# A change to a kernel

A Trainium2 kernel in raw Bass. Each change is traced through the code before it is run; then its result is given, and at the end why.

## The inputs

The reference program's inputs, by name, type and shape:

~~~text
L0_attn_x: float32 [2, 512, 256]
L0_attn_Wq: float32 [3, 256, 256]
L0_attn_Wk: float32 [3, 256, 256]
L0_attn_Wv: float32 [3, 256, 256]
L0_attn_fc_w: float32 [256, 256]
L0_attn_fc_b: float32 [256]
L0_ffn_W_up: float32 [1024, 256]
L0_ffn_W_gate: float32 [1024, 256]
L0_ffn_W_down: float32 [256, 1024]
L1_attn_W_Q: float32 [16, 256, 128]
L1_attn_W_K: float32 [16, 256, 128]
L1_attn_W_V: float32 [16, 256, 128]
L1_attn_W_O: float32 [16, 128, 256]
L1_attn_b_Q: float32 [16, 128]
L1_attn_b_K: float32 [16, 128]
L1_attn_b_V: float32 [16, 128]
L1_attn_b_O: float32 [256]
L1_ffn_weight: float32 [256, 256]
L1_ffn_bias: float32 [256]
~~~

## The kernel

This version passes the check below. Parts that the changes do not touch are left out, as marked.

~~~python
from contextlib import ExitStack
import concourse.bass as bass
from concourse import mybir
F32 = mybir.dt.float32
F32R = mybir.dt.float32r
BF16 = mybir.dt.bfloat16
ALU = mybir.AluOpType
ACT = mybir.ActivationFunctionType
AX = mybir.AxisListType
RADD = bass.bass_isa.ReduceOp.add
P = 128
D = 256
KD = D // P
HALVES = 2
SEQ = 512
CT = SEQ // P
TILES = HALVES * CT
EPS = 1e-5
H0 = 3
DE = 1024
ECH = DE // P
FFN_STEPS = HALVES * ECH
H1 = 16
DH = 128
PAIRS = H1 // 2
WINDOWS = 2 * H1
QSCALE = float(1.0 / (DH ** 0.5))
MASKED = -1e30
W_COLS = KD * 2 * DH
PACK = 4 * W_COLS + 6
QMAX = 127.0
QMIN = -128.0
ROUND = 1.5 * 2.0 ** 23
def build(nc, x, wq0, wk0, wv0, fcT, fcb, wupT, wgateT, wdownT, pack1, bo1, qw, qb, out):
    ctx = ExitStack()
    with ctx:
        def sb(name, shape, dt=F32, where=ctx):
            return where.enter_context(nc.sbuf_tensor(name, shape, dt))
        def sem(name):
            return ctx.enter_context(nc.semaphore(name))
        X = sb("X", [P, TILES, D])
        XN = sb("XN", [P, CT, D])
        XT_hi = sb("XT_hi", [P, KD, HALVES * SEQ], F32R)
        XT_lo = sb("XT_lo", [P, KD, HALVES * SEQ], F32R)
        ident = sb("ident", [P, P])
        ident_b = sb("ident_b", [P, P], BF16)
        ones = sb("ones", [P, P])
        causal = sb("causal", [P, P], BF16)
        neg_half = sb("neg_half", [P, CT])
        fcb_bc = sb("fcb_bc", [P, D])
        bo_bc = sb("bo_bc", [P, D])
        qb_bc = sb("qb_bc", [P, D])
        ws_bc = sb("ws_bc", [P, D])
        wqT = sb("wqT", [P, KD, D], BF16)
        ln_st = sb("ln_st", [P, CT, 6])
        ln_mv = sb("ln_mv", [P, CT, 2])
        ln_ve = sb("ln_ve", [P, CT])
        ln_rs = sb("ln_rs", [P, CT])
        T_up = sb("T_up", [P, KD, DE], F32R)
        T_gate = sb("T_gate", [P, KD, DE], F32R)
        T_down = sb("T_down", [P, ECH, D], F32R)
        w_abs = sb("w_abs", [P, 3])
        w_sum = sb("w_sum", [P, 3])
        tscale = sb("tscale", [P, 3])
        thalf = sb("thalf", [P, 3])
        tnhalf = sb("tnhalf", [P, 3])
# ... lines 67 to 100 left out
        SIL = sb("SIL", [P, 3, SEQ])
        HID = sb("HID", [P, 3, SEQ])
# ... lines 103 to 107 left out
        K_lo = sb("K_lo", [P, 2, SEQ], F32R)
        V_hi = sb("V_hi", [P, TILES, 2 * DH], F32R)
        V_lo = sb("V_lo", [P, TILES, 2 * DH], F32R)
        PR = sb("PR", [P, CT, SEQ])
        PT_hi = sb("PT_hi", [P, CT, SEQ], F32R)
# ... lines 113 to 115 left out
        nmax1 = sb("nmax1", [P, CT])
        sum1 = sb("sum1", [P, CT])
        rec1 = sb("rec1", [P, CT])
        xam = sb("xam", [P, CT])
        xs = sb("xs", [P, CT])
        xinv = sb("xinv", [P, CT])
        XQ1 = sb("XQ1", [P, CT, D])
        XQ2 = sb("XQ2", [P, CT, D])
        XQ_b = sb("XQ_b", [P, CT, D], BF16)
        XQT = sb("XQT", [P, CT, KD, P], BF16)
        Yq = sb("Yq", [P, CT, D])
        OUT = sb("OUT", [P, TILES, D])
        bank = [ctx.enter_context(nc.psum_tensor(f"bank{i}", [P, 512], F32)) for i in range(8)]
        ld_x = [sem(f"ld_x{b}") for b in range(HALVES)]
        ld_qk0, ld_v0, ld_bias, ld_qw = sem("ld_qk0"), sem("ld_v0"), sem("ld_bias"), sem("ld_qw")
        ld_w = [sem(f"ld_w{i}") for i in range(3)]
        ld_pack = sem("ld_pack")
        st_out = sem("st_out")
        pool_step, consts = sem("pool_step"), sem("consts")
        ln_stats, ln_aggr, ln_var = sem("ln_stats"), sem("ln_aggr"), sem("ln_var")
        ln_rstd, ln_norm = sem("ln_rstd"), sem("ln_norm")
        xt_psum, xt_hi, xt_lo = sem("xt_psum"), sem("xt_hi"), sem("xt_lo")
        x_biased, x_added = sem("x_biased"), sem("x_added")
        qw_step, qw_diag = sem("qw_step"), sem("qw_diag")
        pj0_psum, pj0_hi, pj0_done = sem("pj0_psum"), sem("pj0_hi"), sem("pj0_done")
        s0_psum, s0_max, s0_exp = sem("s0_psum"), sem("s0_max"), sem("s0_exp")
        e0_hi, e0_lo, r0 = sem("e0_hi"), sem("e0_lo"), sem("r0")
        o0_psum = sem("o0_psum")
        t_abs, t_sum, t_step, t_neg, t_ready = (sem(n) for n in ("t_abs", "t_sum", "t_step", "t_neg", "t_ready"))
        up_psum, gate_psum, silu_done, prod_done = (sem(n) for n in ("up_psum", "gate_psum", "silu_done", "prod_done"))
        hid_hi, hid_lo, down_done = sem("hid_hi"), sem("hid_lo"), sem("down_done")
        wa_hi, wa_dve, wa_pool = sem("wa_hi"), sem("wa_dve"), sem("wa_pool")
        wb_dve, wb_pool = sem("wb_dve"), sem("wb_pool")
        pj_psum, pj_hi, pj_lo = sem("pj_psum"), sem("pj_hi"), sem("pj_lo")
        s_psum, s_max, s_exp, s_rec, p_norm = (sem(n) for n in ("s_psum", "s_max", "s_exp", "s_rec", "p_norm"))
        t_psum, pt_hi, t_free = sem("t_psum"), sem("pt_hi"), sem("t_free")
        z_psum, z_hi, z_free = sem("z_psum"), sem("z_hi"), sem("z_free")
        o_psum, o_free = sem("o_psum"), sem("o_free")
        q_step, q_ready, qt_psum, qt_done, y_psum, y_scaled, y_done = (
            sem(n) for n in ("q_step", "q_ready", "qt_psum", "qt_done", "y_psum", "y_scaled", "y_done"))
        block = ctx.enter_context(nc.Block())
        LN_BANKS = {0: (0, 1), 1: (6, 7), 2: (0, 1), 3: (0, 1), 4: (0, 1), 5: (4, 5)}
        GF_USES = 2 * H0
        WS_USE, WQT_USE = GF_USES, GF_USES + 1
        def y_use(s, j):
            return GF_USES + 2 + (j if s == 0 else 2 + 6 * (s - 1) + CT + j)
        def v_use(s, m):
            return GF_USES + 4 + 6 * s + m
        def pj0_bank(use):
            return bank[3 + use % 3]
        def q_bank(t):
            return bank[3 * (t % 2)][:].bitcast(BF16)
        def split_mm(pe, dst, a_hi, a_lo, b_hi, b_lo, first, last, share=False):
            pe.matmul(dst, a_hi, b_hi, start=first, stop=False, skip_group_check=share)
            pe.matmul(dst, a_hi, b_lo, start=False, stop=False, skip_group_check=share)
            return pe.matmul(dst, a_lo, b_hi, start=False, stop=last, skip_group_check=share)
        def half_cols(b, c=0, n=CT):
            return slice(b * SEQ + c * P, b * SEQ + (c + n) * P)
        @block.sync
        def _(sp):
            sp.dma_start(X[:, 0:CT, :], x[0].rearrange("(c p) d -> p c d", p=P)).then_inc(ld_x[0], 16)
            sp.dma_start(X[:, CT:TILES, :], x[1].rearrange("(c p) d -> p c d", p=P)).then_inc(ld_x[1], 16)
            sp.dma_start(Wv_sb[:], wv0.rearrange("h (k p) e -> p (h k) e", p=P)).then_inc(ld_v0, 16)
            sp.dma_start(fcT_sb[:], fcT.rearrange("(k p) o -> p k o", p=P)).then_inc(ld_v0, 16)
            for i, w in enumerate((wupT, wgateT)):
                sp.dma_start(wraw[:, i, :].rearrange("p (k e) -> p k e", k=KD),
                             w.rearrange("(k p) e -> p k e", p=P)).then_inc(ld_w[i], 16)
            sp.dma_start(wraw[:, 2, :].rearrange("p (k d) -> p k d", k=ECH),
                         wdownT.rearrange("(k p) d -> p k d", p=P)).then_inc(ld_w[2], 16)
            sp.dma_start(stage[:], pack1[0]).then_inc(ld_pack, 16)
            with sp.Fori(1, PAIRS) as p:
                sp.wait_ge(wb_dve, p)
                sp.wait_ge(wb_pool, p)
                sp.dma_start(stage[:], pack1[p]).then_inc(ld_pack, 16)
            for b in range(HALVES):
                for c in range(CT):
                    t = CT * b + c
                    sp.wait_ge(y_done, t + 1)
                    sp.dma_start(out[b, c * P:(c + 1) * P, :], OUT[:, t, :]).then_inc(st_out, 16)
            sp.wait_ge(st_out, 16 * TILES)
        @block.tensor
        def _(pe):
            def layernorm_turn(k):
                b = k % 2
                b0, b1 = LN_BANKS[k]
                for c in range(CT):
                    pe.wait_ge(ln_norm, CT * k + c + 1)
                    for j, bk in enumerate((b0, b1)):
                        mm = pe.transpose(bank[bk][:, c * P:(c + 1) * P], XN[:, c, j * P:(j + 1) * P], ident[:])
                mm.then_inc(xt_psum, 1)
            pe.wait_ge(consts, 1)
            for g in range(GF_USES):
                h = g % H0
                pe.wait_ge(*((ld_qk0, 32) if g < H0 else (ld_v0, 32)))
                if g >= 3:
                    pe.wait_ge(pj0_done, g - 2)
# ... lines 212 to 235 left out
            def project_y(s):
                b, h = divmod(s, H0)
                pe.wait_ge(xt_lo, 2 * (b + 1))
                for j in range(KD):
                    use = y_use(s, j)
                    pe.wait_ge(pj0_done, use - 2)
                    for k in range(KD):
                        mm = split_mm(pe, pj0_bank(use)[:], GF_hi[:, h, k, j * P:(j + 1) * P],
                                      GF_lo[:, h, k, j * P:(j + 1) * P], XT_hi[:, k, half_cols(b)],
                                      XT_lo[:, k, half_cols(b)], k == 0, k == KD - 1)
                    mm.then_inc(pj0_psum, 1)
            def scores0(s, m):
                b, h = divmod(s, H0)
                i = CT * s + m
                if i >= 3:
                    pe.wait_ge(s0_exp, i - 2)
                for k in range(KD):
                    mm = split_mm(pe, bank[i % 3][:], XT_hi[:, k, half_cols(b, m, 1)], XT_lo[:, k, half_cols(b, m, 1)],
                                  Y_hi[:, k, :], Y_lo[:, k, :], k == 0, k == KD - 1)
                mm.then_inc(s0_psum, 1)
            def values0(s, m):
                b, h = divmod(s, H0)
                use = v_use(s, m)
                pe.wait_ge(pj0_done, use - 2)
                for k in range(KD):
                    mm = split_mm(pe, pj0_bank(use)[:, 0:D], XT_hi[:, k, half_cols(b, m, 1)],
                                  XT_lo[:, k, half_cols(b, m, 1)], GF_hi[:, H0 + h, k, :], GF_lo[:, H0 + h, k, :],
                                  k == 0, k == KD - 1)
                mm.then_inc(pj0_psum, 1)
# ... lines 265 to 307 left out
            def down(q):
                b, e = divmod(q, ECH)
                pe.wait_ge(hid_lo, q + 1)
                if e == 0:
                    pe.wait_ge(x_added, CT * (HALVES + b))
                for c in range(CT):
                    dst = bank[6 + c // 2][:, (c % 2) * D:(c % 2 + 1) * D]
                    pe.matmul(dst, HID_hi[:, q % 3, c * P:(c + 1) * P], T_down[:, e, :],
                              start=(e == 0 and c % 2 == 0), stop=False, skip_group_check=True)
                    mm = pe.matmul(dst, HID_lo[:, q % 3, c * P:(c + 1) * P], T_down[:, e, :],
                                   start=False, stop=(e == ECH - 1), skip_group_check=True)
                mm.then_inc(down_done, 1)
            layernorm_turn(2)
# ... lines 321 to 329 left out
            for q in range(FFN_STEPS - 2, FFN_STEPS):
                down(q)
                if q == FFN_STEPS - 2:
                    layernorm_turn(4)
            def project_qk(w, ww, which):
                b, h = divmod(ww % 4, 2)
                use3 = 3 * ww + which
                pe.wait_ge(pj_lo, 3 * w + which - 1)
                for k in range(KD):
                    cols = slice(h * DH, (h + 1) * DH)
                    mm = split_mm(pe, bank[use3 % 2][:], W_hi[:, which, k, cols], W_lo[:, which, k, cols],
                                  XT_hi[:, k, half_cols(b)], XT_lo[:, k, half_cols(b)], k == 0, k == KD - 1)
                mm.then_inc(pj_psum, 1)
            def project_v(w, ww):
                b, part = divmod(ww % 4, 2)
                use3 = 3 * ww + 2
                pe.wait_ge(pj_lo, 3 * w + 1)
                for i in range(2):
                    c = 2 * part + i
                    for k in range(KD):
                        mm = split_mm(pe, bank[use3 % 2][:, i * 2 * DH:(i + 1) * 2 * DH],
                                      XT_hi[:, k, half_cols(b, c, 1)], XT_lo[:, k, half_cols(b, c, 1)],
                                      W_hi[:, 2, k, :], W_lo[:, 2, k, :], k == 0, k == KD - 1)
                mm.then_inc(pj_psum, 1)
            def scores(w, ww, c):
                slot = ww % 2
                if c == 0:
                    pe.wait_ge(pj_lo, 3 * w + 2)
                if not (isinstance(w, int) and w == 0 and c < 2):
                    pe.wait_ge(s_exp, 4 * w + c - 1)
                n = max((c + 1) * P, 2 * P)
                dst = bank[2 + c % 2]
                cols = slice(c * P, (c + 1) * P)
                pe.matmul(dst[:, 0:n], Q_hi[:, slot, cols], K_hi[:, slot, 0:n], start=True, stop=False)
                pe.matmul(dst[:, cols], ident_b[:], causal[:], start=False, stop=False, skip_group_check=True)
                pe.matmul(dst[:, 0:n], Q_hi[:, slot, cols], K_lo[:, slot, 0:n], start=False, stop=False)
                pe.matmul(dst[:, 0:n], Q_lo[:, slot, cols], K_hi[:, slot, 0:n], start=False,
                          stop=True).then_inc(s_psum, 1)
            def turn(w, c):
                pe.wait_ge(p_norm, 4 * w + c + 1)
                pe.wait_ge(t_free, 4 * w + c + 1)
                for j in range(c + 1):
                    mm = pe.transpose(bank[4 + c % 2][:, j * P:(j + 1) * P], PR[:, c, j * P:(j + 1) * P], ident[:])
                mm.then_inc(t_psum, 1)
            def attend(w, ww, p):
                b, h = divmod(ww, 2)
                pe.wait_ge(t_free, 4 * w + 6)
                pe.wait_ge(z_free, w + 1)
                if h == 0:
                    pe.wait_ge(pj_lo, 12 * p + 6 * (b + 1))
                for j in range(CT):
                    q0 = min(j * P, SEQ - 2 * P)
                    v = (slice(None), CT * b + j, slice(h * DH, (h + 1) * DH))
                    mm = split_mm(pe, bank[6][:, q0:SEQ], V_hi[v], V_lo[v], PT_hi[:, j, q0:SEQ], PT_lo[:, j, q0:SEQ],
                                  j == 0, j == CT - 1, share=True)
                mm.then_inc(z_psum, 1)
            def project_out(p, b):
                pe.wait_ge(wb_dve, p + 1)
                pe.wait_ge(wb_pool, p + 1)
                pe.wait_ge(z_free, 4 * p + 2 * b + 3)
                for r in range(2):
                    pe.wait_ge(o_free, 4 * p + 2 * b + r + 1)
                    for i in range(2):
                        cols = slice((2 * r + i) * P, (2 * r + i + 1) * P)
                        for h in range(2):
                            mm = split_mm(pe, bank[7][:, i * D:(i + 1) * D], Z_hi[:, h, cols], Z_lo[:, h, cols],
                                          WO_hi[:, h, :], WO_lo[:, h, :], h == 0, h == 1)
                    mm.then_inc(o_psum, 1)
            def pair(p, last):
                for ww in range(4):
                    w = 4 * p + ww
                    ahead = not (last and ww >= 2)
                    for c in range(CT):
                        turn(w, c)
                        if not (last and ww == 3):
                            scores(w + 1, ww + 1, c)
                    if ahead:
                        if ww == 2:
                            pe.wait_ge(wa_dve, p + 2)
                            pe.wait_ge(wa_pool, p + 2)
                        project_qk(w + 2, ww + 2, 0)
                    attend(w, ww, p)
                    if ahead:
                        project_qk(w + 2, ww + 2, 1)
                        project_v(w + 2, ww + 2)
                    if ww % 2 == 1:
                        project_out(p, ww // 2)
                    if last and ww == 3:
                        int8_linear(0)
            def int8_linear(b):
                for c in range(CT):
                    t = CT * b + c
                    pe.wait_ge(q_ready, t + 1)
                    if t >= 2:
                        pe.wait_ge(qt_done, t - 1)
                    turned = q_bank(t)
                    for k in range(KD):
                        mm = pe.transpose(turned[:, k * P:(k + 1) * P],
                                          XQ_b[:, c, k * P:(k + 1) * P], ident_b[:])
                    mm.then_inc(qt_psum, 1)
                for c in range(CT):
                    t = CT * b + c
                    pe.wait_ge(qt_done, t + 1)
                    if t >= 2:
                        pe.wait_ge(y_scaled, t - 1)
                    for k in range(KD):
                        mm = pe.matmul(bank[1 + t % 2][:, 0:D], XQT[:, c, k, :], wqT[:, k, :],
                                       start=(k == 0), stop=(k == KD - 1))
                    mm.then_inc(y_psum, 1)
            pe.wait_ge(wa_dve, 1)
            pe.wait_ge(wa_pool, 1)
            pe.wait_ge(xt_lo, 10)
            for w in range(2):
                for which in range(2):
                    use = 3 * w + which
                    if use < 2:
# ... lines 446 to 450 left out
                        mm.then_inc(pj_psum, 1)
                    else:
                        project_qk(w, w, which)
                project_v(w, w)
            pe.wait_ge(gate_psum, FFN_STEPS)
            pe.wait_ge(prod_done, FFN_STEPS)
# ... lines 457 to 460 left out
            with pe.Fori(0, PAIRS - 1) as p:
                pair(p, False)
            pair(PAIRS - 1, True)
            int8_linear(1)
        @block.scalar
        def _(act):
# ... lines 467 to 469 left out
            for dst, row in ((fcb_bc, fcb), (bo_bc, bo1), (qb_bc, qb)):
                act.dma_start(dst[:], row.rearrange("(a d) -> a d", a=1).to_broadcast([P, D])).then_inc(ld_bias, 16)
            def layernorm_hi(k):
                b = k % 2
                act.wait_ge(xt_psum, k + 1)
                for j, bk in enumerate(LN_BANKS[k]):
                    act.copy(XT_hi[:, j, half_cols(b)], bank[bk][:]).then_inc(xt_hi, 1)
            for g in range(GF_USES):
                act.wait_ge(pj0_psum, g + 1)
                act.mul(GF_hi[:, g, :, :].rearrange("p k e -> p (k e)"), pj0_bank(g)[:],
                        1.0 / D ** 0.5 if g < H0 else 1.0 / H0).then_inc(pj0_hi, 1)
            layernorm_hi(0)
            layernorm_hi(1)
            def y_hi(s):
                for j in range(KD):
                    use = y_use(s, j)
                    act.wait_ge(pj0_psum, use + 1)
                    act.copy(Y_hi[:, j, :], pj0_bank(use)[:]).then_inc(pj0_hi, 1)
            y_hi(0)
            for s in range(HALVES * H0):
                def exp0(m):
                    i = CT * s + m
                    act.wait_ge(s0_max, i + 1)
                    if s > 0:
                        act.wait_ge(e0_lo, CT * (s - 1) + m + 1)
                    act.activation(E0[:, m, :], bank[i % 3][:], ACT.Exp, bias=nmax0[:, m:m + 1], scale=1.0,
                                   accum_out=sum0[:, m:m + 1]).then_inc(s0_exp, 1)
                def v_hi(m):
                    use = v_use(s, m)
                    act.wait_ge(pj0_psum, use + 1)
                    act.wait_ge(r0, CT * s + m + 1)
                    act.activation(V0_hi[:, m, :], pj0_bank(use)[:, 0:D], ACT.Copy,
                                   scale=rec0[:, m:m + 1]).then_inc(pj0_hi, 1)
# ... lines 503 to 510 left out
            def silu(q):
                act.wait_ge(up_psum, q + 1)
                if q >= 3:
                    act.wait_ge(prod_done, q - 2)
                act.activation(SIL[:, q % 3, :], bank[2 + q % 2][:], ACT.Silu, scale=tscale[:, 0:1]).then_inc(silu_done, 1)
            def hidden_hi(q):
                act.wait_ge(prod_done, q + 1)
                if q >= 3:
                    act.wait_ge(down_done, q - 2)
                act.copy(HID_hi[:, q % 3, :], HID[:, q % 3, :]).then_inc(hid_hi, 1)
            layernorm_hi(2)
            act.wait_ge(t_step, 2)
# ... lines 523 to 529 left out
            layernorm_hi(4)
            def project_hi(w, ww, which):
                b, h = divmod(ww % 4, 2)
                use3 = 3 * ww + which
                act.wait_ge(pj_psum, 3 * w + which + 1)
                src = bank[use3 % 2][:]
                if which == 2:
                    t0 = CT * b + 2 * h
                    ins = act.copy(V_hi[:, t0:t0 + 2, :].rearrange("p t e -> p (t e)"), src)
                else:
                    dst = (Q_hi, K_hi)[which][:, ww % 2, :]
                    ins = act.activation(dst, src, ACT.Identity, bias=bqk[:, 2 * which + h:2 * which + h + 1], scale=1.0)
                ins.then_inc(pj_hi, 1)
            def exp1(w, c):
                act.wait_ge(s_max, 4 * w + c + 1)
                act.activation(PR[:, c, 0:(c + 1) * P], bank[2 + c % 2][:, 0:(c + 1) * P], ACT.Exp,
                               bias=nmax1[:, c:c + 1], scale=1.0, accum_out=sum1[:, c:c + 1]).then_inc(s_exp, 1)
            def probs_hi(w, c):
                act.wait_ge(t_psum, 4 * w + c + 1)
                act.copy(PT_hi[:, 0:c + 1, c * P:(c + 1) * P],
                         bank[4 + c % 2][:, 0:(c + 1) * P].rearrange("p (j q) -> p j q", q=P)).then_inc(pt_hi, 1)
            def z_high(w, h):
                act.wait_ge(z_psum, w + 1)
                act.activation(Z_hi[:, h, :], bank[6][:], ACT.Identity, bias=bv[:, h:h + 1], scale=1.0).then_inc(z_hi, 1)
            act.wait_ge(wa_dve, 1)
            for w in range(2):
                for which in range(3):
                    project_hi(w, w, which)
            for c in range(CT):
                exp1(0, c)
            layernorm_hi(5)
            act.wait_ge(wb_dve, 1)
            def pair(p, last):
                for ww in range(4):
                    w = 4 * p + ww
                    ahead = not (last and ww >= 2)
                    for c in range(CT):
                        probs_hi(w, c)
                        if not (last and ww == 3):
                            exp1(w + 1, c)
                    if ahead:
                        if ww == 2:
                            act.wait_ge(wa_dve, p + 2)
                        project_hi(w + 2, ww + 2, 0)
                    if ww == 0:
                        act.wait_ge(wb_dve, p + 1)
                    z_high(w, ww % 2)
                    if ahead:
                        project_hi(w + 2, ww + 2, 1)
                        project_hi(w + 2, ww + 2, 2)
            with act.Fori(0, PAIRS - 1) as p:
                pair(p, False)
            pair(PAIRS - 1, True)
            for t in range(TILES):
                act.wait_ge(qt_psum, t + 1)
                c = t % CT
                if t >= CT:
                    act.wait_ge(y_psum, t - CT + 1)
                act.copy(XQT[:, c, :, :].rearrange("p k n -> p (k n)"),
                         q_bank(t)[:, 0:D]).then_inc(qt_done, 1)
        @block.gpsimd
        def _(pool):
            pool.memset(ident[:], 0.0).then_inc(pool_step, 1)
            pool.memset(causal[:], 0.0).then_inc(pool_step, 1)
            pool.memset(ones[:], 1.0).then_inc(pool_step, 1)
            pool.memset(neg_half[:], -0.5).then_inc(pool_step, 1)
            pool.wait_ge(pool_step, 4)
            pool.affine_select(out=ident[:], in_=ident[:], compare_op=ALU.not_equal, fill=1.0, base=0,
                               pattern=[[-1, P]], channel_multiplier=1).then_inc(pool_step, 1)
            pool.affine_select(out=causal[:], in_=causal[:], compare_op=ALU.is_ge, fill=MASKED, base=0,
                               pattern=[[-1, P]], channel_multiplier=1).then_inc(pool_step, 1)
            pool.wait_ge(pool_step, 6)
            pool.tensor_copy(ident_b[:], ident[:]).then_inc(consts, 1)
            def rstd(k):
                pool.wait_ge(ln_var, k + 1)
                pool.tensor_tensor(ln_rs[:], ln_ve[:], neg_half[:], ALU.pow).then_inc(ln_rstd, 1)
            def add_bias(k, bias):
                b = k % 2
                pool.wait_ge(ln_norm, CT * (k + 1))
                for c in range(CT):
                    t = CT * b + c
                    pool.tensor_tensor(X[:, t, :], X[:, t, :], bias[:], ALU.add).then_inc(x_biased, 1)
            rstd(0)
            pool.wait_ge(ld_bias, 48)
            rstd(1)
            add_bias(0, fcb_bc)
            add_bias(1, fcb_bc)
            for s in range(HALVES * H0):
                for m in range(CT):
                    pool.wait_ge(e0_hi, CT * s + m + 1)
                    pool.tensor_tensor(E0_lo[:, m, :], E0[:, m, :], E0_hi[:, m, :], ALU.subtract).then_inc(e0_lo, 1)
                if s == 1:
                    pool.wait_ge(t_abs, 3)
                    nc.gpsimd.partition_all_reduce(w_sum[:], w_abs[:], P, RADD).then_inc(t_sum, 1)
                if s == H0:
                    rstd(2)
            rstd(3)
            def split_a(p):
                pool.wait_ge(wa_hi, 2 * p + 2)
                for i in range(1, 3):
                    last = pool.tensor_tensor(W_lo[:, i, :, :].rearrange("p k e -> p (k e)"),
                                              stage[:, i * W_COLS:(i + 1) * W_COLS],
                                              W_hi[:, i, :, :].rearrange("p k e -> p (k e)"), ALU.subtract)
                last.then_inc(wa_pool, 1)
            def split_b(p):
                pool.wait_ge(wb_dve, p + 1)
                pool.tensor_tensor(WO_lo[:].rearrange("p h o -> p (h o)"), stage[:, 3 * W_COLS:4 * W_COLS],
                                   WO_hi[:].rearrange("p h o -> p (h o)"), ALU.subtract).then_inc(wb_pool, 1)
            split_a(0)
            for q in range(FFN_STEPS):
                pool.wait_ge(hid_hi, q + 1)
                if q >= 3:
                    pool.wait_ge(down_done, q - 2)
                pool.tensor_tensor(HID_lo[:, q % 3, :], HID[:, q % 3, :], HID_hi[:, q % 3, :],
                                   ALU.subtract).then_inc(hid_lo, 1)
                if q == ECH + 1:
# ... lines 646 to 649 left out
            def normalise(w):
                pool.wait_ge(s_rec, w + 1)
                pool.tensor_tensor(PR[:, 0, 0:P], PR[:, 0, 0:P], rec1[:, 0:1].to_broadcast([P, P]),
                                   ALU.mult).then_inc(p_norm, 1)
                for c in range(1, CT):
                    pool.tensor_scalar(PR[:, c, 0:(c + 1) * P], PR[:, c, 0:(c + 1) * P], rec1[:, c:c + 1], 1.0,
                                       ALU.mult, ALU.mult).then_inc(p_norm, 1)
            split_b(0)
            normalise(0)
            def pair(p, last):
                for ww in range(4):
                    if ww == 2 and not last:
                        split_a(p + 1)
                    if not (last and ww == 3):
                        normalise(4 * p + ww + 1)
                    if last and ww == 1:
                        rstd(6)
                        add_bias(6, qb_bc)
                if not last:
                    split_b(p + 1)
# ... lines 670 to 675 left out
        def _(dve):
            def layernorm(k):
                b = k % 2
                tiles = range(CT * b, CT * b + CT)
                for c, t in enumerate(tiles):
                    dve.bn_stats(ln_st[:, c, :], X[:, t, :]).then_inc(ln_stats, 1)
                dve.wait_ge(ln_stats, CT * (k + 1))
                for c in range(CT):
                    dve.bn_aggr(ln_mv[:, c, :], ln_st[:, c, :]).then_inc(ln_aggr, 1)
                dve.wait_ge(ln_aggr, CT * (k + 1))
                dve.tensor_scalar(ln_ve[:], ln_mv[:, :, 1], EPS, None, ALU.add).then_inc(ln_var, 1)
                dve.wait_ge(ln_rstd, k + 1)
                for c, t in enumerate(tiles):
                    dve.tensor_scalar(XN[:, c, :], X[:, t, :], ln_mv[:, c, 0:1], ln_rs[:, c:c + 1],
                                      ALU.subtract, ALU.mult).then_inc(ln_norm, 1)
            def layernorm_lo(k, signal=xt_lo):
                b = k % 2
                for j, bk in enumerate(LN_BANKS[k]):
                    dve.wait_ge(xt_hi, 2 * k + j + 1)
                    dve.tensor_tensor(XT_lo[:, j, half_cols(b)], bank[bk][:], XT_hi[:, j, half_cols(b)],
                                      ALU.subtract).then_inc(signal, 1)
# ... lines 697 to 699 left out
            dve.wait_ge(ld_qw, 16)
            dve.tensor_reduce(qam[:], qw_sb[:], AX.X, ALU.max, apply_absolute_value=True).then_inc(qw_step, 1)
            dve.wait_ge(qw_step, 1)
            dve.tensor_scalar(qws[:], qam[:], 1e-8, 1.0 / QMAX, ALU.max, ALU.mult).then_inc(qw_step, 1)
            dve.wait_ge(qw_step, 2)
            dve.wait_ge(consts, 1)
            dve.reciprocal(qinv[:], qws[:]).then_inc(qw_step, 1)
            for k in range(KD):
                last = dve.tensor_scalar(diag[:, k, :], ident[:], qws[:, k:k + 1], None, ALU.mult)
            last.then_inc(qw_diag, 1)
            dve.wait_ge(qw_step, 3)
            for k in range(KD):
                dve.tensor_scalar(qw_sb[:, k, :], qw_sb[:, k, :], qinv[:, k:k + 1], QMAX, ALU.mult,
                                  ALU.min).then_inc(qw_step, 1)
            dve.wait_ge(qw_step, 5)
            dve.tensor_scalar(qw_sb[:], qw_sb[:], QMIN, ROUND, ALU.max, ALU.add).then_inc(qw_step, 1)
            dve.wait_ge(qw_step, 6)
            dve.tensor_scalar(wq_b[:], qw_sb[:], ROUND, None, ALU.subtract).then_inc(qw_diag, 1)
# ... lines 718 to 734 left out
            def y_low(s):
                for j in range(KD):
                    use = y_use(s, j)
                    acts[0] += 1
                    dve.wait_ge(pj0_hi, acts[0])
                    dve.tensor_tensor(Y_lo[:, j, :], pj0_bank(use)[:], Y_hi[:, j, :],
                                      ALU.subtract).then_inc(pj0_done, 1)
            def max0(s, m):
                i = CT * s + m
                dve.wait_ge(s0_psum, i + 1)
                dve.tensor_reduce(nmax0[:, m:m + 1], bank[i % 3][:], AX.X, ALU.max, negate=True).then_inc(s0_max, 1)
            def after_exp0(s, m):
                i = CT * s + m
                dve.wait_ge(s0_exp, i + 1)
                dve.reciprocal(rec0[:, m:m + 1], sum0[:, m:m + 1]).then_inc(r0, 1)
                dve.tensor_copy(E0_hi[:, m, :], E0[:, m, :]).then_inc(e0_hi, 1)
            def v_low(s, m):
                use = v_use(s, m)
                acts[0] += 1
                dve.wait_ge(pj0_hi, acts[0])
                dve.scalar_tensor_tensor(V0_lo[:, m, :], pj0_bank(use)[:, 0:D], rec0[:, m:m + 1], V0_hi[:, m, :],
                                         ALU.mult, ALU.subtract).then_inc(pj0_done, 1)
            def ternary_abs(i):
                dve.wait_ge(ld_w[i], 16)
                dve.tensor_reduce(w_abs[:, i:i + 1], wraw[:, i, :], AX.X, ALU.add,
                                  apply_absolute_value=True).then_inc(t_abs, 1)
            def ternary_scales():
                dve.wait_ge(t_sum, 1)
                dve.tensor_scalar(tscale[:], w_sum[:], 1.0 / (DE * D), 1e-8, ALU.mult, ALU.add).then_inc(t_step, 1)
                dve.wait_ge(t_step, 1)
                dve.tensor_scalar(thalf[:], tscale[:], 0.5, None, ALU.mult)
                dve.tensor_scalar(tnhalf[:], tscale[:], -0.5, None, ALU.mult)
                dve.tensor_scalar(gdscale[:], tscale[:, 1:2], tscale[:, 2:3], None, ALU.mult).then_inc(t_step, 1)
            def ternary(i, dst):
                dve.wait_ge(t_step, 2)
                if i > 0:
                    dve.wait_ge(t_ready, i)
                dve.tensor_scalar(tneg[:], wraw[:, i, :], tnhalf[:, i:i + 1], None, ALU.is_lt).then_inc(t_neg, 1)
                dve.wait_ge(t_neg, i + 1)
                dve.scalar_tensor_tensor(dst, wraw[:, i, :], thalf[:, i:i + 1], tneg[:], ALU.is_gt,
                                         ALU.subtract).then_inc(t_ready, 1)
            def add_half(b, stage_no, psum_of, scalar=None):
                for c in range(CT):
                    t = CT * b + c
                    dve.wait_ge(x_biased, CT * (b + 1)) if stage_no == 0 else None
                    src = bank[6 + c // 2][:, (c % 2) * D:(c % 2 + 1) * D]
                    if scalar is None:
                        dve.tensor_tensor(X[:, t, :], src, X[:, t, :], ALU.add).then_inc(x_added, 1)
                    else:
                        dve.scalar_tensor_tensor(X[:, t, :], src, scalar, X[:, t, :], ALU.mult,
                                                 ALU.add).then_inc(x_added, 1)
                dve.wait_ge(x_added, CT * (HALVES * stage_no + b + 1))
# ... lines 787 to 815 left out
            def load_a(p):
                dve.wait_ge(ld_pack, 16 * p + 16)
                cols = lambda i: slice(i * W_COLS, (i + 1) * W_COLS)
                flat = lambda t, i: t[:, i, :, :].rearrange("p k e -> p (k e)")
                dve.tensor_scalar(flat(W_hi, 0), stage[:, cols(0)], QSCALE, None, ALU.mult).then_inc(wa_hi, 1)
                dve.tensor_copy(flat(W_hi, 1), stage[:, cols(1)])
                dve.tensor_copy(flat(W_hi, 2), stage[:, cols(2)]).then_inc(wa_hi, 1)
                dve.tensor_scalar(bqk[:, 0:2], stage[:, 4 * W_COLS:4 * W_COLS + 2], QSCALE, None, ALU.mult)
                dve.tensor_copy(bqk[:, 2:4], stage[:, 4 * W_COLS + 2:4 * W_COLS + 4])
                dve.wait_ge(wa_hi, 2 * p + 1)
                dve.scalar_tensor_tensor(flat(W_lo, 0), stage[:, cols(0)], QSCALE, flat(W_hi, 0), ALU.mult,
                                         ALU.subtract).then_inc(wa_dve, 1)
            def load_b(p):
                dve.wait_ge(ld_pack, 16 * p + 16)
                dve.tensor_copy(bv[:], stage[:, 4 * W_COLS + 4:4 * W_COLS + 6])
                dve.tensor_copy(WO_hi[:].rearrange("p h o -> p (h o)"),
                                stage[:, 3 * W_COLS:4 * W_COLS]).then_inc(wb_dve, 1)
# ... lines 833 to 857 left out
            dve.memset(xam[:], 0.0).then_inc(o_free, 1)
            def project_lo(w, ww, which):
                b, h = divmod(ww % 4, 2)
                use3 = 3 * ww + which
                dve.wait_ge(pj_hi, 3 * w + which + 1)
                src = bank[use3 % 2][:]
                if which == 2:
                    t0 = CT * b + 2 * h
                    flat = lambda t: t[:, t0:t0 + 2, :].rearrange("p t e -> p (t e)")
                    ins = dve.tensor_tensor(flat(V_lo), src, flat(V_hi), ALU.subtract)
                else:
                    hi, lo = ((Q_hi, Q_lo), (K_hi, K_lo))[which]
                    ins = dve.scalar_tensor_tensor(lo[:, ww % 2, :], src, bqk[:, 2 * which + h:2 * which + h + 1],
                                                   hi[:, ww % 2, :], ALU.add, ALU.subtract)
                ins.then_inc(pj_lo, 1)
            def max1(w, c):
                dve.wait_ge(s_psum, 4 * w + c + 1)
                dve.tensor_reduce(nmax1[:, c:c + 1], bank[2 + c % 2][:, 0:(c + 1) * P], AX.X, ALU.max,
                                  negate=True).then_inc(s_max, 1)
            def recip1(w):
                dve.wait_ge(s_exp, 4 * w + 4)
                dve.reciprocal(rec1[:], sum1[:]).then_inc(s_rec, 1)
            def probs_lo(w, c):
                dve.wait_ge(pt_hi, 4 * w + c + 1)
                dve.tensor_tensor(PT_lo[:, 0:c + 1, c * P:(c + 1) * P],
                                  bank[4 + c % 2][:, 0:(c + 1) * P].rearrange("p (j q) -> p j q", q=P),
                                  PT_hi[:, 0:c + 1, c * P:(c + 1) * P], ALU.subtract).then_inc(t_free, 1)
            def z_low(w, h):
                dve.wait_ge(z_hi, w + 1)
                dve.scalar_tensor_tensor(Z_lo[:, h, :], bank[6][:], bv[:, h:h + 1], Z_hi[:, h, :], ALU.add,
                                         ALU.subtract).then_inc(z_free, 1)
            def add_out(p, b):
                for r in range(2):
                    dve.wait_ge(o_psum, 4 * p + 2 * b + r + 1)
                    rows = X[:, CT * b + 2 * r:CT * b + 2 * r + 2, :].rearrange("p t d -> p (t d)")
                    dve.tensor_tensor(rows, bank[7][:], rows, ALU.add).then_inc(o_free, 1)
            project_lo(0, 0, 0)
            project_lo(0, 0, 1)
            dve.wait_ge(xt_psum, 5)
            layernorm(5)
            project_lo(0, 0, 2)
            for which in range(3):
                project_lo(1, 1, which)
            for c in range(CT):
                max1(0, c)
            recip1(0)
            load_b(0)
            layernorm_lo(5, t_free)
            dve.wait_ge(x_biased, 2 * TILES)
            def pair(p, last):
                for ww in range(4):
                    w = 4 * p + ww
                    ahead = not (last and ww >= 2)
                    for c in range(CT):
                        probs_lo(w, c)
                        if not (last and ww == 3):
                            max1(w + 1, c)
                    if ahead:
                        project_lo(w + 2, ww + 2, 0)
                    if not (last and ww == 3):
                        recip1(w + 1)
                    z_low(w, ww % 2)
                    if ahead:
                        project_lo(w + 2, ww + 2, 1)
                        project_lo(w + 2, ww + 2, 2)
                    if ww % 2 == 1:
                        add_out(p, ww // 2)
                    if ww == 1 and not last:
                        load_a(p + 1)
                    if last and ww == 1:
                        dve.wait_ge(o_free, 4 * p + 3)
                        layernorm(6)
                        quantise(0)
                if not last:
                    load_b(p + 1)
            def quantise(b):
                n = 5 * b
                if b == 1:
                    dve.wait_ge(y_scaled, CT)
                dve.wait_ge(ln_norm, CT * (7 + b))
                dve.tensor_reduce(xam[:], XN[:], AX.X, ALU.max, apply_absolute_value=True).then_inc(q_step, 1)
                dve.wait_ge(q_step, n + 1)
                dve.tensor_scalar(xs[:], xam[:], 1.0 / QMAX, 1e-12, ALU.mult, ALU.max).then_inc(q_step, 1)
                dve.wait_ge(q_step, n + 2)
                dve.reciprocal(xinv[:], xs[:]).then_inc(q_step, 1)
                dve.wait_ge(q_step, n + 3)
                for c in range(CT):
                    last = dve.tensor_scalar(XQ1[:, c, :], XN[:, c, :], xinv[:, c:c + 1], QMAX, ALU.mult, ALU.min)
                last.then_inc(q_step, 1)
                dve.wait_ge(q_step, n + 4)
                dve.tensor_scalar(XQ2[:], XQ1[:], QMIN, ROUND, ALU.max, ALU.add).then_inc(q_step, 1)
                dve.wait_ge(q_step, n + 5)
                for c in range(CT):
                    if b == 1 and c == 0:
                        dve.wait_ge(qt_psum, CT)
                    dve.tensor_scalar(XQ_b[:, c, :], XQ2[:, c, :], ROUND, None, ALU.subtract).then_inc(q_ready, 1)
            def dequantise(b):
                for c in range(CT):
                    t = CT * b + c
                    dve.wait_ge(y_psum, t + 1)
                    dve.scalar_tensor_tensor(Yq[:, c, :], bank[1 + t % 2][:, 0:D], xs[:, c:c + 1], ws_bc[:],
                                             ALU.mult, ALU.mult).then_inc(y_scaled, 1)
                for c in range(CT):
                    t = CT * b + c
                    dve.wait_ge(y_scaled, t + 1)
                    dve.wait_ge(x_biased, 2 * TILES + t + 1)
                    dve.tensor_tensor(OUT[:, t, :], Yq[:, c, :], X[:, t, :], ALU.add).then_inc(y_done, 1)
            with dve.Fori(0, PAIRS - 1) as p:
                pair(p, False)
            pair(PAIRS - 1, True)
            dequantise(0)
            dve.wait_ge(o_free, 4 * PAIRS + 1)
            layernorm(7)
            quantise(1)
            dequantise(1)
def kernel(**inputs):
    import numpy as np
    import concourse.bacc as bacc
    from concourse.bass_utils import run_bass_kernel_spmd
    def arr(name):
        return np.ascontiguousarray(inputs[name])
    def by_pair(w):
        w = w.reshape(PAIRS, 2, KD, P, DH).transpose(0, 3, 2, 1, 4)
        return w.reshape(PAIRS, P, W_COLS)
    wo = arr("L1_attn_W_O").reshape(PAIRS, 2, DH, D).transpose(0, 2, 1, 3).reshape(PAIRS, P, W_COLS)
    biases = [arr(f"L1_attn_b_{n}").reshape(PAIRS, 2, DH).transpose(0, 2, 1) for n in "QKV"]
    pack = np.concatenate([by_pair(arr(f"L1_attn_W_{n}")) for n in "QKV"] + [wo] + biases, axis=2)
    arrays = {
        "x": arr("L0_attn_x"),
# ... lines 987 to 993 left out
    }
    nc = bacc.Bacc("TRN2", target_bir_lowering=False, num_devices=1)
    aps = [nc.dram_tensor(n, a.shape, mybir.dt.from_np(a.dtype), kind="ExternalInput").ap() for n, a in arrays.items()]
    out = nc.dram_tensor("out", (HALVES, SEQ, D), F32, kind="ExternalOutput").ap()
# ... lines 998 to 1000 left out
~~~

## The check

Each version is built for the chip and then run in the instruction-level simulator with its race detector on. The run must end, and the outputs must be finite and agree with the reference within bounds. A version can fail by a data race, a semaphore race, a deadlock, NaN or inf, wrong values, a read of memory that it has not written, or a refusal by the build. The simulator fills memory that was never written with NaN and refuses most reads of bytes that still belong to an earlier tile.

## Change 1, to the kernel above

~~~diff
--- before.py
+++ after.py
@@ -45,7 +45,9 @@
         ident = sb("ident", [P, P])
         ident_b = sb("ident_b", [P, P], BF16)
         ones = sb("ones", [P, P])
-        causal = sb("causal", [P, P], BF16)
+        ident_r = sb("ident_r", [P, P], F32R)
+        causal = sb("causal", [P, 3 * P], F32R)
+        causal_raw = sb("causal_raw", [P, 3 * P])
         neg_half = sb("neg_half", [P, CT])
         fcb_bc = sb("fcb_bc", [P, D])
         bo_bc = sb("bo_bc", [P, D])
@@ -131,7 +133,7 @@
         ld_w = [sem(f"ld_w{i}") for i in range(3)]
         ld_pack = sem("ld_pack")
         st_out = sem("st_out")
-        pool_step, consts = sem("pool_step"), sem("consts")
+        pool_step, consts, masks = sem("pool_step"), sem("consts"), sem("masks")
         ln_stats, ln_aggr, ln_var = sem("ln_stats"), sem("ln_aggr"), sem("ln_var")
         ln_rstd, ln_norm = sem("ln_rstd"), sem("ln_norm")
         xt_psum, xt_hi, xt_lo = sem("xt_psum"), sem("xt_hi"), sem("xt_lo")
@@ -154,6 +156,14 @@
         q_step, q_ready, qt_psum, qt_done, y_psum, y_scaled, y_done = (
             sem(n) for n in ("q_step", "q_ready", "qt_psum", "qt_done", "y_psum", "y_scaled", "y_done"))
         block = ctx.enter_context(nc.Block())
+        ORDER = [("T", 0), ("T", 1), ("S", 0), ("T", 2), ("S", 1), ("T", 3), ("Q", 0), ("S", 2), ("A", 0),
+                 ("S", 3), ("K", 1), ("V", 2), ("O", 0)]
+        def window_work(ww, last):
+            ahead = not (last and ww >= 2)
+            for kind, c in ORDER:
+                if (kind in "QKV" and not ahead) or (kind == "S" and last and ww == 3) or (kind == "O" and ww % 2 == 0):
+                    continue
+                yield kind, c
         LN_BANKS = {0: (0, 1), 1: (6, 7), 2: (0, 1), 3: (0, 1), 4: (0, 1), 5: (4, 5)}
         GF_USES = 2 * H0
         WS_USE, WQT_USE = GF_USES, GF_USES + 1
@@ -361,7 +371,9 @@
                 dst = bank[2 + c % 2]
                 cols = slice(c * P, (c + 1) * P)
                 pe.matmul(dst[:, 0:n], Q_hi[:, slot, cols], K_hi[:, slot, 0:n], start=True, stop=False)
-                pe.matmul(dst[:, cols], ident_b[:], causal[:], start=False, stop=False, skip_group_check=True)
+                m0 = max(c - 1, 0) * P
+                pe.matmul(dst[:, m0:m0 + 2 * P], ident_r[:], causal[:, P:3 * P] if c == 0 else causal[:, 0:2 * P],
+                          start=False, stop=False, skip_group_check=True)
                 pe.matmul(dst[:, 0:n], Q_hi[:, slot, cols], K_lo[:, slot, 0:n], start=False, stop=False)
                 pe.matmul(dst[:, 0:n], Q_lo[:, slot, cols], K_hi[:, slot, 0:n], start=False,
                           stop=True).then_inc(s_psum, 1)
@@ -398,24 +410,24 @@
             def pair(p, last):
                 for ww in range(4):
                     w = 4 * p + ww
-                    ahead = not (last and ww >= 2)
-                    for c in range(CT):
-                        turn(w, c)
-                        if not (last and ww == 3):
+                    if ww == 2 and not last:
+                        pe.wait_ge(wa_dve, p + 2)
+                        pe.wait_ge(wa_pool, p + 2)
+                    for kind, c in window_work(ww, last):
+                        if kind == "T":
+                            turn(w, c)
+                        elif kind == "S":
                             scores(w + 1, ww + 1, c)
-                    if ahead:
-                        if ww == 2:
-                            pe.wait_ge(wa_dve, p + 2)
-                            pe.wait_ge(wa_pool, p + 2)
-                        project_qk(w + 2, ww + 2, 0)
-                    attend(w, ww, p)
-                    if ahead:
-                        project_qk(w + 2, ww + 2, 1)
-                        project_v(w + 2, ww + 2)
-                    if ww % 2 == 1:
-                        project_out(p, ww // 2)
-                    if last and ww == 3:
-                        int8_linear(0)
+                        elif kind == "A":
+                            if last and ww == 3:
+                                int8_linear(0)
+                            attend(w, ww, p)
+                        elif kind == "V":
+                            project_v(w + 2, ww + 2)
+                        elif kind == "O":
+                            project_out(p, ww // 2)
+                        else:
+                            project_qk(w + 2, ww + 2, c)
             def int8_linear(b):
                 for c in range(CT):
                     t = CT * b + c
@@ -562,21 +574,19 @@
             def pair(p, last):
                 for ww in range(4):
                     w = 4 * p + ww
-                    ahead = not (last and ww >= 2)
-                    for c in range(CT):
-                        probs_hi(w, c)
-                        if not (last and ww == 3):
-                            exp1(w + 1, c)
-                    if ahead:
-                        if ww == 2:
-                            act.wait_ge(wa_dve, p + 2)
-                        project_hi(w + 2, ww + 2, 0)
                     if ww == 0:
                         act.wait_ge(wb_dve, p + 1)
-                    z_high(w, ww % 2)
-                    if ahead:
-                        project_hi(w + 2, ww + 2, 1)
-                        project_hi(w + 2, ww + 2, 2)
+                    if ww == 2 and not last:
+                        act.wait_ge(wa_dve, p + 2)
+                    for kind, c in window_work(ww, last):
+                        if kind == "T":
+                            probs_hi(w, c)
+                        elif kind == "S":
+                            exp1(w + 1, c)
+                        elif kind == "A":
+                            z_high(w, ww % 2)
+                        elif kind != "O":
+                            project_hi(w + 2, ww + 2, c)
             with act.Fori(0, PAIRS - 1) as p:
                 pair(p, False)
             pair(PAIRS - 1, True)
@@ -590,16 +600,18 @@
         @block.gpsimd
         def _(pool):
             pool.memset(ident[:], 0.0).then_inc(pool_step, 1)
-            pool.memset(causal[:], 0.0).then_inc(pool_step, 1)
+            pool.memset(causal_raw[:], 0.0).then_inc(pool_step, 1)
             pool.memset(ones[:], 1.0).then_inc(pool_step, 1)
             pool.memset(neg_half[:], -0.5).then_inc(pool_step, 1)
             pool.wait_ge(pool_step, 4)
             pool.affine_select(out=ident[:], in_=ident[:], compare_op=ALU.not_equal, fill=1.0, base=0,
                                pattern=[[-1, P]], channel_multiplier=1).then_inc(pool_step, 1)
-            pool.affine_select(out=causal[:], in_=causal[:], compare_op=ALU.is_ge, fill=MASKED, base=0,
-                               pattern=[[-1, P]], channel_multiplier=1).then_inc(pool_step, 1)
+            pool.affine_select(out=causal_raw[:, P:2 * P], in_=causal_raw[:, P:2 * P], compare_op=ALU.is_ge,
+                               fill=MASKED, base=0, pattern=[[-1, P]], channel_multiplier=1).then_inc(pool_step, 1)
             pool.wait_ge(pool_step, 6)
             pool.tensor_copy(ident_b[:], ident[:]).then_inc(consts, 1)
+            pool.tensor_copy(ident_r[:], ident[:]).then_inc(masks, 1)
+            pool.tensor_copy(causal[:], causal_raw[:]).then_inc(masks, 1)
             def rstd(k):
                 pool.wait_ge(ln_var, k + 1)
                 pool.tensor_tensor(ln_rs[:], ln_ve[:], neg_half[:], ALU.pow).then_inc(ln_rstd, 1)
@@ -907,21 +919,19 @@
             def pair(p, last):
                 for ww in range(4):
                     w = 4 * p + ww
-                    ahead = not (last and ww >= 2)
-                    for c in range(CT):
-                        probs_lo(w, c)
-                        if not (last and ww == 3):
+                    for kind, c in window_work(ww, last):
+                        if kind == "T":
+                            probs_lo(w, c)
+                        elif kind == "S":
                             max1(w + 1, c)
-                    if ahead:
-                        project_lo(w + 2, ww + 2, 0)
-                    if not (last and ww == 3):
-                        recip1(w + 1)
-                    z_low(w, ww % 2)
-                    if ahead:
-                        project_lo(w + 2, ww + 2, 1)
-                        project_lo(w + 2, ww + 2, 2)
-                    if ww % 2 == 1:
-                        add_out(p, ww // 2)
+                        elif kind == "A":
+                            z_low(w, ww % 2)
+                        elif kind == "O":
+                            add_out(p, ww // 2)
+                        else:
+                            project_lo(w + 2, ww + 2, c)
+                        if (kind == "K" or (last and ww == 2 and kind == "S" and c == CT - 1)):
+                            recip1(w + 1)
                     if ww == 1 and not last:
                         load_a(p + 1)
                     if last and ww == 1:
~~~

### Trace

1. The hunks in order.
 - SBUF names: `causal` grows from [P,128] BF16 to [P,384] F32R. `ident_r` [P,128] F32R and `causal_raw` [P,384] F32 are new. Growth is 1536 + 1536 + 512 - 256 = 3328 bytes per partition; the total cannot be formed because allocations are left out.
 - Semaphore `masks` is new.
 - `ORDER` and `window_work` are new: T0 T1 S0 T2 S1 T3 Q0 S2 A S3 K1 V2 O.
 - `scores`: the mask matmul becomes F32R, 256 columns wide, in bank 2 or 3.
 - PE `pair`: follows ORDER; the `wa_dve`/`wa_pool` waits move to the start of ww 2; `int8_linear(0)` moves ahead of `attend` in the last window.
 - ACT `pair`: follows ORDER; the `wb_dve` and `wa_dve` waits move to window starts.
 - Pool: fills `causal_raw`, then copies to `ident_r` and `causal`, each with a `masks` increment.
 - DVE `pair`: follows ORDER; `recip1` follows K, or S3 in the last pair's ww 2.

2. Mask columns. `causal_raw` is zero, with the triangle in columns 128:256.
 - c=0: m0=0, source columns 128:384 are triangle then zeros, into dst 0:256; n=256.
 - c=1: m0=0, source is zeros then triangle, into 0:256; n=256.
 - c=2: m0=128, into 128:384; n=384. The triangle lands on 256:384.
 - c=3: m0=256, into 256:512; n=512.
 
 Every target lies inside the columns that the `start=True` matmul wrote, so the bits are set and the mask adds. Both operands are F32R in SBUF, each written under an F32R name by `pool.tensor_copy`. The placement is right.

3. Does anything wait on `masks`? No line of the diff does. Of the three copies, `pe.wait_ge(consts, 1)` covers only `ident_b`. PE then passes `pe.wait_ge(wa_pool, 1)` before window work, and `wa_pool` is raised by the last instruction of `split_a(0)`, issued on Pool after both copies. The Trainium skill (GPSIMD Engine Reference) says that each core takes its next instruction after its own share, and that completion requires all eight cores. All cores done with `split_a(0)` therefore means all are done with the copies. The unused semaphore is harmless. On Pool itself, `pool.wait_ge(pool_step, 6)` stands between the `affine_select`s and the copies: 4 memsets + 2 selects = 6.

4. PR and statistics under the new order. Does exp1(w+1,c) overwrite PR[c] before turn(w,c) has read it? On ACT every S c follows T c, and `probs_hi` waits `t_psum, 4 * w + c + 1`. For w=0, c=2: `t_psum` ≥ 3, then exp1(1,2). `sum1` is rewritten only after T0, which follows `p_norm` and hence `s_rec`. `rec1` is rewritten after `s_exp` ≥ 4(w+1)+4, behind turn(w,3) and its `p_norm` wait. `probs_hi` closes the question.

5. Semaphore walk over a middle window, w=5 (p=1, ww=1). `t_free` starts from the two increments of `layernorm_lo(5, t_free)`, so it stands at 22 once window 4 is done.
 - T0 and T1 need 21 and 22. S0 needs `s_exp` 23, given by exp1(5,2) in the previous window.
 - T2 needs `t_free` 23, from probs_lo(5,0). S1 needs `s_exp` 24. T3 needs `t_free` 24.
 - Q for window 7 needs `pj_lo` 20, K of window 6. S2 needs `s_exp` 25, exp1(6,0). A needs `t_free` 26.
 - S3 needs `s_exp` 26, exp1(6,1). K needs `pj_lo` 21, V needs 22.
 - O needs `z_free` 7, z_low(5).
 
 Each producer stands earlier in the shared order on ACT and DVE. `recip1(6)` needs `s_exp` 28, and exp1(6,3) precedes K on ACT. No cycle here.

6. First trip, w=0: T0 and T1 need `t_free` 1 and 2, both supplied. S0 for window 1 needs `s_exp` 3, from the `exp1(0, c)` calls before the loop. This moves too.

7. Buffers across windows. Q/K slot ww%2 for w+2 is written after PE's projection, which follows scores(w,3) in issue order; matmuls complete in program order. V tiles for the next pair are projected from ww 2, after attends 0 and 1 of half 0. `PT_hi` is rewritten after turn(w+1,c), behind attend(w). Z is rewritten after the next attend, behind `project_out`. These hold.

8. Moved waits at ww 2. PE waits `wa_dve, p + 2`. DVE issues `load_a(p+1)` at the end of its ww 1, and needs `ld_pack` (released by `wb_dve` and `wb_pool` ≥ p+1) and PE's and ACT's ww 1 work. Pool reaches `split_a(p+1)` after normalise(4p+2), whose `s_rec` comes in DVE's ww 1. Nothing there needs PE's or ACT's ww 2. ACT's `wb_dve, p + 1` at ww 0 is met by `load_b(p)`, placed before DVE's pair p. No cycle.

9. The last window, p=7, ww=3, w=31. `window_work` yields T0 T1 T2 T3 A O on PE, ACT and DVE. On PE, the A branch is
 `if last and ww == 3: int8_linear(0)` and then `attend(w, ww, p)`. Does `int8_linear(0)` depend on work that follows the attend?
 - `q_ready` 1..4 comes from `quantise(0)` in DVE's last ww 1, so that wait is met.
 - t=0 and t=1 transpose into bank 0 and bank 3 and raise `qt_psum` to 2. The bank 3 readers ended before `s_rec` 32, implied by turn(31,0).
 - t=2 meets `pe.wait_ge(qt_done, t - 1)`, so `qt_done` ≥ 1.

10. Who raises `qt_done`? ACT's `for t in range(TILES)` loop, with `.then_inc(qt_done, 1)`, stands after `pair(PAIRS - 1, True)`. Inside that pair ACT must pass A of w=31: `z_high` with `act.wait_ge(z_psum, w + 1)`, i.e. `z_psum` ≥ 32. The attends of windows 0..30 give 31. The thirty-second is attend(31), which PE issues only after `int8_linear(0)`. Thus PE waits on ACT's loop and ACT waits on PE's attend.

11. Could an unseen increment prime `qt_done`? The later wait `qt_done, t + 1` before reading `XQT` rises to 4 in half 0, so a single unseen increment would not free it. A second cycle exists as well: matmul t=2 waits `y_scaled` ≥ 1 from `dequantise(0)`, after DVE's pair, where `z_low(31)` waits `z_hi` 32. Before the change, `int8_linear(0)` stood behind `attend` and `project_out`, so ACT could leave its pair.

12. Weighing. Mask placement, the missing `masks` wait and the reordering hold on the printed lines (`attend0`, `kernel` and `up_gate` are partly left out and do not bear on the cycle). The cycle at w=31 exists on every schedule: PE stops at `qt_done` ≥ 1, ACT at `z_psum` ≥ 32, DVE at `z_hi` ≥ 32. No earlier fault was found. The forecast is a deadlock.

Verdict before the run: it deadlocks (chance of passing: 3 in 100).

### Result

The version deadlocked.

~~~text
DeadlockException: Deadlock detected!
simulate(): machine quiescent with 26 timeline(s) still parked — deadlock:
  core 0 I-2099: parked on SemWait { wait: SyncWait { sync_type: semaphore, id: 172, ant_name: Some("qt_done"), wait_mode: sem_ge_imm, wait_value: Some(1), wait_reg: None }, receive_overhead_ns: 29 }
  core 0 I-2788: parked on SemWait { wait: SyncWait { sync_type: semaphore, id: 164, ant_name: Some("z_psum"), wait_mode: sem_ge_imm, wait_value: Some(32), wait_reg: None }, receive_overhead_ns: 8 }
  core 0 I-3037: parked on SemWait { wait: SyncWait { sync_type: semaphore, id: 116, ant_name: Some("ln_var"), wait_mode: sem_ge_imm, wait_value: Some(8), wait_reg: None }, receive_overhead_ns: 35 }
[cut]
~~~

## Trying a fix

Steps 9 and 10 found this: I-2099 is PE's `qt_done` wait for 1, I-2788 ACT's `z_psum` wait for 32; the message is cut after `ln_var` 8. `attend` and `project_out` must both precede `int8_linear(0)`, because `add_out` precedes `dequantise(0)`, whose `y_scaled` PE awaits.

~~~diff
--- before.py
+++ after.py
@@ -420,6 +420,4 @@
                             scores(w + 1, ww + 1, c)
                         elif kind == "A":
-                            if last and ww == 3:
-                                int8_linear(0)
                             attend(w, ww, p)
                         elif kind == "V":
@@ -427,4 +425,6 @@
                         elif kind == "O":
                             project_out(p, ww // 2)
+                            if last and ww == 3:
+                                int8_linear(0)
                         else:
                             project_qk(w + 2, ww + 2, c)
~~~

With attend(31) issued, `z_psum` reaches 32 and ACT leaves its pair to raise `qt_done`. With project_out(7, 1) issued, DVE passes `add_out` and dequantise(0) raises `y_scaled`. Banks 0 to 3 have no readers left from the windows, and no count or space changes. The remaining risk is a race or wrong value that the deadlock hid; `wa_pool` orders the mask copies that no `masks` wait covers, so a pass is likely. Chance of passing: 90 in 100.

The patched version passed the check.

The pass confirms that this order clears the deadlock and reveals no further fault; it was not run on a chip. The patch cures it, giving up the placing of `int8_linear(0)` ahead of `attend`. "must both precede" is too strong: it holds only while ACT and DVE keep their order. ACT's copies for half 0 could instead go before the last `z_high`, and `dequantise(0)` before the last `z_low`.

## Why change 1 failed

The deciding rule comes from the code: each engine meets its waits in program order, and no increment may sit behind a wait that needs it. Before the change, `int8_linear(0)` followed `attend` and `project_out`, so ACT's later copy loop was safe. The `ln_var` line is likely Pool's `rstd(7)`, in left-out lines. The waits that close the cycle and the order of their increments do not depend on timing, so a chip would hang as well (not run).

The trace in hindsight. The forecast of a deadlock was right, by the true cause. Steps 9 and 10 decided it, and they hold.

Step 11's second cycle, `y_scaled` against `z_hi` 32, is real in the code but hidden behind the first. The patched version removes it as well, since `attend` and `project_out` are both issued before `int8_linear(0)`. The printed message does not show DVE's `z_hi` wait named in step 12.

The patched version ran to its end with ORDER kept, which agrees with steps 5, 6 and 8. The unawaited `masks` of step 3 raised no race report in that run. No deciding step rested on left-out lines.

To carry over. When a block on one engine is moved ahead of another, list every semaphore that the moved block waits on and check that each partner engine raises it to the awaited count before any wait that depends, directly or through another engine, on work now issued behind that block, above all in the peeled last iteration.
